# A change to a kernel

A Trainium2 kernel in raw Bass. Each change is traced through the code before it is run; then its result is given, and at the end why.

## The inputs

From the reference program:

~~~python
kernel_name = 'mk_cond_seq_d1_seqx_r2_fb3a59'
~~~

The reference program's inputs, by name, type and shape:

~~~text
x: float32 [4, 1024, 512]
cond_1024: float32 [4, 512]
mask_BxS_bk1: bool [4, 1024]
L0_cond_qkv_w: float32 [1536, 512]
L0_cond_qkv_b: float32 [1536]
L0_cond_proj_w: float32 [512, 512]
L0_cond_proj_b: float32 [512]
L0_cond_fc1_w: float32 [2048, 512]
L0_cond_fc1_b: float32 [2048]
L0_cond_fc2_w: float32 [512, 2048]
L0_cond_fc2_b: float32 [512]
L0_cond_ada_w: float32 [3072, 512]
L0_cond_ada_b: float32 [3072]
~~~

## The kernel

This version passes the check below. Parts that the changes do not touch are left out, as marked.

~~~python
from contextlib import ExitStack
import concourse.bass as bass
from concourse import mybir
F32 = mybir.dt.float32
F32R = mybir.dt.float32r
U8 = mybir.dt.uint8
ALU = mybir.AluOpType
ACT = mybir.ActivationFunctionType
AX_X = mybir.AxisListType.X
B, S, C = 4, 1024, 512
HEADS, HD, HIDDEN = 16, 32, 2048
EPS = 1e-6
P = 128
KT = C // P
TT = S // P
G = C // P
HG = HEADS // G
JT = HIDDEN // G // P
N = 512
HALVES = S // N
TILES = HG * TT
STACK = 3 * HD
MASK_ROW = STACK
MAX_ROW = STACK + 1
SCALE = HD ** -0.5
NEG = 1.0e9
QKV_W = 3 * KT * P
# ... lines 28 to 34 stand in the diff
SPREAD_AT = 7
# ... lines 36 to 49 stand in the diff
        if t == SPREAD_AT:
            units.append(("spread", 0))
        if with_proj and t in PROJ_AT:
            units.append(("proj", PROJ_AT.index(t)))
        units.append(("score", t))
    return units
# ... lines 56 to 62 stand in the diff
        def sem(name):
            return ctx.enter_context(nc.semaphore(name))
        w_qkv = sb("w_qkv", [P, QKV_W + 3])
        w_proj = sb("w_proj", [P, C])
        w_raw = sb("w_raw", [P, FC1_W + JT])
        w_hi = sb("w_hi", [P, FC1_W], F32R)
        w_lo = sb("w_lo", [P, FC1_W], F32R)
        fc1_bias = sb("fc1_bias", [P, JT])
        attn_acc = sb("attn_acc", [P, TT, C])
        x_next = sb("x_next", [P, TT, C])
        mlp_acc = sb("mlp_acc", [P, TT, C])
        h1 = sb("h1", [P, KT, S])
        q_st = sb("q_st", [P, HG, S], F32R)
        k_st = sb("k_st", [P, HG, S], F32R)
        v_tok = sb("v_tok", [P, TT, P])
        attn_ch = sb("attn_ch", [P, S])
        mask_u8 = sb("mask_u8", [P, S], U8)
        gate1 = sb("gate1", [P, C])
        gate2 = sb("gate2", [P, C])
        den_row = sb("den_row", [2 * HG, S], F32R)
        ident = sb("ident", [P, P])
        head_ones = sb("head_ones", [2 * HG, P])
        head_sel = sb("head_sel", [2 * HG, P], F32R)
        neg_max = sb("neg_max", [P, TILES])
        den = sb("den", [P, TILES])
        inv_den = sb("inv_den", [P, TILES])
        stat = sb("stat", [P, 4 * TILES])
        stat_t = sb("stat_t", [4 * TILES, P])
# ... lines 91 to 99 left out
        cond = sb("cond", [P, KT * B])
        silu = sb("silu", [P, KT * B])
        def in_turn(*layouts):
            made = []
            for layout in layouts:
                with ExitStack() as turn:
                    made.append([turn.enter_context(nc.sbuf_tensor(n, s, d)) for n, s, d in layout])
            return made
        (h2_hi, h2_lo), (ada_w,) = in_turn(
            [("h2_hi", [P, KT, S], F32R), ("h2_lo", [P, KT, S], F32R)],
            [("ada_w", [P, 4, KT, C], F32)],
        )
        ctx.enter_context(nc.sbuf_tensor("h2_region", [P, 2 * KT * S], F32))
        big = in_turn(
# ... lines 114 to 127 stand in the diff
        tail = ctx.enter_context(nc.psum_tensor("tail", [P, S], F32))
        consts_ready = sem("consts_ready")
        ident_zero = sem("ident_zero")
        stacks_primed = sem("stacks_primed")
        small_loaded = sem("small_loaded")
# ... lines 133 to 139 left out
        gates_stored = sem("gates_stored")
# ... lines 141 to 149 left out
        even_out = [sem("even1_out"), sem("even2_out")]
        odd_out = [sem("odd1_out"), sem("odd2_out")]
# ... lines 152 to 164 left out
        wqkv_loaded = sem("wqkv_loaded")
        wproj_loaded = sem("wproj_loaded")
        wq_scaled = sem("wq_scaled")
        qkv_full = sem("qkv_full")
        q_full_ready = sem("q_full_ready")
        k_full_ready = sem("k_full_ready")
        q_hi_ready = sem("q_hi_ready")
# ... lines 172 to 177 stand in the diff
        stack_loaded = sem("stack_loaded")
        score_full = sem("score_full")
        neg_max_ready = sem("neg_max_ready")
        exp_done = sem("exp_done")
# ... lines 182 to 191 left out
        attn_ready = sem("attn_ready")
# ... lines 193 to 198 left out
        gelu_ready = sem("gelu_ready")
        u_hi_ready = sem("u_hi_ready")
        u_ready = sem("u_ready")
        fc2_full = sem("fc2_full")
        fc2_added = sem("fc2_added")
        block = ctx.enter_context(nc.Block())
        def token_tiles(part):
            return slice(0, TT) if part is None else slice(part * TT // 2, (part + 1) * TT // 2)
        def row_block(dram, b):
            return dram[bass.ds(b, 1)].rearrange("o (t p) c -> p (o t) c", p=P)
        w2_hi = q_st[:, 0:HG // 2, :].rearrange("p h s -> p (h s)")
        w2_lo = q_st[:, HG // 2:HG, :].rearrange("p h s -> p (h s)")
        def norm_place(which, t):
            if which == 1 and t < TT // 2:
                return (tail, pair[0])[t // 2], (t % 2) * N
            return pair[1 + t % 2], (t // 2 % 2) * N
        def fc_weights(part, alone):
            return (w2_hi, w2_lo) if part and alone else (w_hi, w_lo)
        def place(units, what, i):
            return pair[units.index((what, i)) % 3]
        def at(dram, i):
# ... lines 220 to 234 left out
        def _(sp):
            sp.dma_start(cond[:, :], cond_t).then_inc(small_loaded, 16)
            sp.dma_start(ada_bias[:, :], ada_bt).then_inc(small_loaded, 16)
            sp.dma_start(gate_bias[:, :], ada_bg.broadcast_to((B, 2 * C))).then_inc(small_loaded, 16)
# ... lines 239 to 241 left out
            sp.dma_start(mask_u8[:, :], mask[0:1].broadcast_to((P, S))).then_inc(mask_loaded, 16)
            sp.dma_start(w_qkv[:, :], at(wqkv, 0)).then_inc(wqkv_loaded, 16)
# ... lines 244 to 248 left out
            sp.dma_start(w_proj[:, :], at(wproj, 0)).then_inc(wproj_loaded, 16)
            sp.dma_start(attn_acc[:, :, :], proj_b.broadcast_to((P, TT, C))).then_inc(acc_loaded, 16)
            sp.dma_start(w_raw[:, :], at(wfc1, 0)).then_inc(raw_loaded, 16)
            sp.dma_start(mlp_acc[:, :, :], fc2_b.broadcast_to((P, TT, C))).then_inc(mlp_acc_loaded, 16)
# ... lines 253 to 261 left out
            def load_fc2(m, g):
                sp.wait_ge(w_ready, 2 * m + 1)
                sp.dma_start(w_raw[:, 0:FC2_W], at(wfc2, g)).then_inc(raw_loaded, 16)
            def load_next_fc1(m, g):
                sp.wait_ge(w_ready, 2 * m + 2)
                sp.dma_start(w_raw[:, :], at(wfc1, g + 1 if not known(g, G - 1) else 0)).then_inc(raw_loaded, 16)
            def step(n, g, m, b, ln1=None, ln2=None, fin=None):
# ... lines 269 to 276 left out
                if ln1 is not None:
                    sp.dma_start(mask_u8[:, :], mask[bass.ds(ln1, 1)].broadcast_to((P, S))).then_inc(mask_loaded, 16)
                sp.wait_ge(v_ch_ready, HALVES * (n + 1))
                sp.dma_start(w_qkv[:, :], at(wqkv, g + 1)).then_inc(wqkv_loaded, 16)
# ... lines 281 to 290 left out
                if known(n, 0):
                    sp.wait_ge(gates_ready, 2)
                    sp.dma_start(gate_dram, gate_rows[:, :]).then_inc(gates_stored, 16)
                    sp.wait_ge(gates_stored, 16)
# ... lines 295 to 297 left out
                sp.dma_start(q_st[MAX_ROW:MAX_ROW + 2, :, :].bitcast(F32).rearrange("r h (t j) -> r (h t) j", j=P),
                             stat_t[0:2 * TILES, :]).then_inc(rows_loaded, 16)
                sp.dma_start(den_row[:, :].bitcast(F32).rearrange("h (t j) -> h t j", j=P),
                             stat_t[2 * TILES:4 * TILES, :]).then_inc(den_loaded, 16)
# ... lines 302 to 305 left out
                if fin is not None:
                    sp.wait_ge(final_ready, b)
                    sp.dma_start(row_block(out, fin), x_next[:, :, :]).then_inc(out_stored, 16)
                    sp.dma_start(mlp_acc[:, :, :], fc2_b.broadcast_to((P, TT, C))).then_inc(mlp_acc_loaded, 16)
# ... lines 310 to 313 left out
                if not known(g, 0):
                    sp.wait_ge(proj_full, TT * n)
                    sp.dma_start(w_proj[:, :], at(wproj, g)).then_inc(wproj_loaded, 16)
                if known(g, G - 1) and not last_batch:
                    sp.wait_ge(proj_full, TT * (n + 1))
                    sp.dma_start(w_proj[:, :], at(wproj, 0)).then_inc(wproj_loaded, 16)
# ... lines 320 to 322 left out
            with sp.Fori(0, G - 1) as g:
                m = g + (B - 1) * G
                sp.wait_ge(w_ready, 2 * m + 2)
                sp.dma_start(w_raw[:, :], at(wfc1, g + 1)).then_inc(raw_loaded, 16)
# ... lines 327 to 330 left out
            sp.wait_ge(wqkv_loaded, 16 * (B * G + 1))
# ... lines 332 to 337 left out
        def _(pool):
            nc.gpsimd.memset(ident[:, :], 0.0).then_inc(ident_zero, 1)
# ... lines 340 to 342 left out
            nc.gpsimd.affine_select(out=ident[:, :], in_=ident[:, :], compare_op=ALU.not_equal, fill=1.0,
                                    base=0, pattern=[[-1, P]], channel_multiplier=1).then_inc(consts_ready, 1)
# ... lines 345 to 351 left out
            nc.gpsimd.tensor_copy(head_sel[:, :], head_ones[:, :]).then_inc(consts_ready, 1)
            def split_low(part, m, alone=False):
                hi, lo = fc_weights(part, alone)
                pool.wait_ge(w_hi_ready, 2 * m + part + 1)
                for c in range(FC2_W // N):
                    cols = slice(c * N, (c + 1) * N)
                    done = nc.gpsimd.tensor_tensor(lo[:, cols], w_raw[:, cols], hi[:, cols].bitcast(F32), ALU.subtract)
                done.then_inc(w_ready, 1)
            def u_low(m):
                for i in range(JT * HALVES):
                    j, half = i % JT, i // JT
                    cols = slice(half * N, (half + 1) * N)
                    pool.wait_ge(u_hi_ready, JT * HALVES * m + i + 1)
                    nc.gpsimd.tensor_tensor(u_lo[:, j, cols], u_full[:, i % 4, :], u_hi[:, j, cols].bitcast(F32),
                                            ALU.subtract).then_inc(u_ready, 1)
            def h2_low(b, part):
                for t in range(TT)[token_tiles(part)]:
                    pool.wait_ge(h2_split, TT * b + t + 1)
                    cols = slice(t * P, (t + 1) * P)
                    nc.gpsimd.tensor_tensor(h2_lo[:, :, cols], attn_acc[:, t, :].rearrange("p (k c) -> p k c", c=P),
                                            h2_hi[:, :, cols].bitcast(F32), ALU.subtract).then_inc(h2_ready, 1)
            def step(n, g, m, b, ln1=None, ln2=None, fin=None):
# ... lines 374 to 376 left out
                nc.gpsimd.tensor_tensor(q_lo[:, :], qf[:, :], q_hi[:, :].bitcast(F32), ALU.subtract).then_inc(q_lo_ready, 1)
# ... lines 378 to 380 left out
                nc.gpsimd.tensor_tensor(k_lo[:, :], kf[:, :], k_hi[:, :].bitcast(F32), ALU.subtract).then_inc(k_lo_ready, 1)
# ... lines 382 to 398 left out
        def norm_evacuate(eng_is_act, which, b, t):
            for k in range(KT):
                src, o = norm_place(which, t)
                src = src[:, o + k * P:o + (k + 1) * P]
                dst = h1[:, k, t * P:(t + 1) * P] if which == 0 else attn_acc[:, t, k * P:(k + 1) * P]
                sh = mod[:, 2 * KT * which + k:2 * KT * which + k + 1]
                sc = mod[:, 2 * KT * which + KT + k:2 * KT * which + KT + k + 1]
                if eng_is_act:
                    done = nc.scalar.activation(dst, src, ACT.Identity, bias=sh, scale=sc)
                else:
                    done = nc.vector.tensor_scalar(dst, src, sc, sh, ALU.mult, ALU.add)
            done.then_inc((odd_out if t % 2 else even_out)[which], 1)
        @block.scalar
        def _(act):
            act.wait_ge(small_loaded, 48)
            nc.scalar.activation(silu[:, :], cond[:, :], ACT.Exp, scale=-1.0).then_inc(silu_exp, 1)
            def standard_deviation(which, b, part=None):
# ... lines 416 to 421 stand in the diff
                    evacuate(1, b, t)
                    act.wait_ge((odd_out if t % 2 else even_out)[1], TT // 2 * b + t // 2 + 1)
                    nc.scalar.activation(h2_hi[:, :, t * P:(t + 1) * P],
                                         attn_acc[:, t, :].rearrange("p (k c) -> p k c", c=P), ACT.Copy).then_inc(h2_split, 1)
            def gelus(m, src, ln1=None, ln2=None):
                for i in range(JT * HALVES):
                    j = i % JT
                    act.wait_ge(fc1_full, JT * HALVES * m + i + 1)
                    if i >= 4:
                        act.wait_ge(u_ready, JT * HALVES * m + i - 3)
                    nc.scalar.activation(u_full[:, i % 4, :], src[:, (i % 2) * N:(i % 2 + 1) * N], ACT.Gelu_apprx_tanh,
                                         bias=fc1_bias[:, j:j + 1]).then_inc(gelu_ready, 1)
# ... lines 434 to 446 left out
            def set_mask_rows(b):
                act.wait_ge(mask_loaded, 16 * (b + 1))
                act.wait_ge(stacks_primed, 1)
                row = mask_u8[MASK_ROW:MASK_ROW + 1, :].unsqueeze(1).broadcast_to((1, HG, S))
                nc.scalar.activation(k_st[MASK_ROW:MASK_ROW + 1, :, :], row, ACT.Copy, scale=NEG, bias=-NEG).then_inc(mask_rows, 1)
                nc.scalar.activation(q_st[MASK_ROW:MASK_ROW + 1, :, :], row, ACT.Copy).then_inc(mask_rows, 1)
            act.wait_ge(consts_ready, 2)
            standard_deviation(0, 0)
# ... lines 455 to 460 stand in the diff
                act.wait_ge(q_full_ready, HALVES * (n + 1))
                nc.scalar.activation(q_hi[:, :], qf[:, :], ACT.Copy).then_inc(q_hi_ready, 1)
                if ln2 is not None:
                    norm2_first_half(ln2)
                act.wait_ge(k_full_ready, HALVES * (n + 1))
                nc.scalar.activation(k_hi[:, :], kf[:, :], ACT.Copy).then_inc(k_hi_ready, 1)
                if ln1 is not None:
# ... lines 468 to 486 stand in the diff
                if m is not None:
                    act.wait_ge(fc2_full, TT * (m + 1))
                units = key_major_units(not known(g, 0))
                for t in range(TILES):
                    kt, h = t // HG, t % HG
                    act.wait_ge(score_t_full, TILES * n + t + 1)
                    if kt >= 2 and h == 0:
                        act.wait_ge(probs_used, HALVES * (TT * n + kt - 1))
                    nc.scalar.activation(probs[:, (kt % 2) * HG + h, :], place(units, "score", t)[:, :], ACT.Exp).then_inc(exp_done, 1)
# ... lines 496 to 501 left out
            with act.Fori(0, G - 1) as g:
                m = g + (B - 1) * G
                gelus(m, pair[0])
                act.wait_ge(fc2_full, TT * (m + 1))
                fc2_high(m + 1, alone=True)
            gelus(B * G - 1, pair[0])
        @block.vector
        def _(dve):
# ... lines 510 to 516 left out
            def modulation(which):
                vecs = slice(2 * KT * which, 2 * KT * (which + 1))
                for b in range(B):
                    last = nc.vector.tensor_tensor(mod_all[:, b, vecs],
                                                   tail[:, 0:NMOD * B].rearrange("p (f b) -> p b f", b=B)[:, b, vecs],
                                                   ada_bias[:, vecs], ALU.add)
                last.then_inc(mod_step, 1)
                dve.wait_ge(mod_step, 2 * which + 1)
                sc = mod_all[:, :, (2 * which + 1) * KT:(2 * which + 2) * KT]
                nc.vector.tensor_scalar(sc, sc, 1.0, None, ALU.add).then_inc(mod_step, 1)
                dve.wait_ge(mod_step, 2 * which + 2)
            def gate_row(row):
                nc.vector.tensor_tensor(gate_rows[:, row * C:(row + 1) * C], (tail[0:B, N:2 * N], pair[1][0:B, 0:N])[row],
                                        gate_bias[:, row * C:(row + 1) * C], ALU.add).then_inc(gates_ready, 1)
            def pick_mod(which, b):
                if not known(b, 0):
                    dve.wait_ge(even_out[which], TT // 2 * b)
                vecs = slice(2 * KT * which, 2 * KT * (which + 1))
                nc.vector.tensor_copy(mod[:, vecs], mod_all[:, bass.ds(b, 1), vecs].rearrange("p o f -> p (o f)")).then_inc(mod_ready[which], 1)
            def statistics(which, part=None):
                ts = range(TT)[token_tiles(part)]
                for t in ts:
                    last = nc.vector.bn_stats(bn6[:, t, :], x_next[:, t, :])
                last.then_inc(norm_step[which], 1)
            def normalize(which, b, dst, part=None):
                ts = token_tiles(part)
                index = b if part is None else 2 * b + part
                done = 3 * index
                for t in range(TT)[ts]:
                    last = nc.vector.bn_aggr(mean_var[:, t, :], bn6[:, t, :])
                last.then_inc(var_ready[which], 1)
                dve.wait_ge(std_ready[which], index + 1)
# ... lines 549 to 565 left out
            def evacuate2(b):
                dve.wait_ge(h2_split, TT * b + TT // 2)
                for t in range(TT // 2, TT):
                    if t % 2:
                        dve.wait_ge(norm_t[1], TT * b + t + 1)
                        norm_evacuate(False, 1, b, t)
                        dve.wait_ge(odd_out[1], TT // 2 * b + t // 2 + 1)
                    else:
                        dve.wait_ge(even_out[1], TT // 2 * b + t // 2 + 1)
                    nc.vector.tensor_copy(h2_hi[:, :, t * P:(t + 1) * P],
                                          attn_acc[:, t, :].rearrange("p (k c) -> p k c", c=P)).then_inc(h2_split, 1)
            def gate_sum(acc, gate, gated, part=None):
                for t in range(TT)[token_tiles(part)]:
                    last = nc.vector.tensor_tensor(acc[:, t, :], acc[:, t, :], gate[:, :], ALU.mult)
                last.then_inc(gated, 1)
            def add_residual(acc, ready, part=None):
                for t in range(TT)[token_tiles(part)]:
                    last = nc.vector.tensor_tensor(x_next[:, t, :], x_next[:, t, :], acc[:, t, :], ALU.add)
                if ready is not None:
                    last.then_inc(ready, 1)
            def scale_q_weights(n):
                dve.wait_ge(wqkv_loaded, 16 * n + 16)
                for cols in (slice(0, KT * P), slice(QKV_W, QKV_W + 1)):
                    nc.vector.tensor_scalar(w_qkv[:, cols], w_qkv[:, cols], SCALE, None, ALU.mult).then_inc(wq_scaled, 1)
# ... lines 590 to 600 left out
            def fc1_high(m):
                dve.wait_ge(raw_loaded, 32 * m + 16)
                for c in range(FC1_W // N):
                    cols = slice(c * N, (c + 1) * N)
                    nc.vector.tensor_copy(w_hi[:, cols], w_raw[:, cols])
                nc.vector.tensor_copy(fc1_bias[:, :], w_raw[:, FC1_W:FC1_W + JT]).then_inc(w_hi_ready, 1)
            def u_high(m, ln1=None):
                for i in range(JT * HALVES):
                    j, half = i % JT, i // JT
                    dve.wait_ge(gelu_ready, JT * HALVES * m + i + 1)
                    nc.vector.tensor_copy(u_hi[:, j, half * N:(half + 1) * N], u_full[:, i % 4, :]).then_inc(u_hi_ready, 1)
                    if ln1 is not None and i >= 2 and i % 2 == 0:
                        evacuate1(ln1, i - 1)
                if ln1 is not None:
                    evacuate1(ln1, TT - 1)
            def add_projection(tiles, n, b, src):
                dve.wait_ge(acc_loaded, 16 * (b + 1))
                for tt in tiles:
# ... lines 619 to 632 stand in the diff
            def step(n, g, m, b, ln1=None, ln2=None, fin=None):
                if m is not None:
                    fc1_high(m)
                if ln2 is not None:
                    dve.wait_ge(x_again, 32 * b)
# ... lines 638 to 640 left out
                mask_q_or_k(n, 0, qf, q_full_ready)
# ... lines 642 to 650 left out
                    dve.wait_ge(norm_step[0], 3 * ln1 + 1)
                    pick_mod(0, ln1)
                mask_q_or_k(n, 1, kf, k_full_ready)
                if ln1 is not None:
                    normalize(0, ln1, x_next)
# ... lines 656 to 662 stand in the diff
                    dve.wait_ge(ada_done, 3)
                    gate_row(0)
                    dve.wait_ge(ada_done, 6)
                    gate_row(1)
                    modulation(1)
                if ln1 is not None:
                    dve.wait_ge(mod_ready[0], ln1 + 1)
                    if m is None:
                        for t in range(1, TT, 2):
                            evacuate1(ln1, t)
                if m is not None:
# ... lines 674 to 682 stand in the diff
                dve.wait_ge(neg_max_ready, TILES * (n + 1))
                nc.vector.tensor_copy(stat[:, 0:TILES].bitcast(F32R), neg_max[:, :]).then_inc(stat_step, 1)
                dve.wait_ge(stat_step, 3 * n + 1)
                nc.vector.tensor_tensor(stat[:, TILES:2 * TILES], neg_max[:, :], stat[:, 0:TILES], ALU.subtract)
                dve.wait_ge(exp_done, 2 * TILES * n + TILES)
                nc.vector.reciprocal(inv_den[:, :], den[:, :]).then_inc(stat_step, 1)
                dve.wait_ge(stat_step, 3 * n + 2)
                nc.vector.tensor_copy(stat[:, 2 * TILES:3 * TILES].bitcast(F32R), inv_den[:, :]).then_inc(stat_step, 1)
                dve.wait_ge(stat_step, 3 * n + 3)
                nc.vector.tensor_tensor(stat[:, 3 * TILES:4 * TILES], inv_den[:, :], stat[:, 2 * TILES:3 * TILES],
# ... lines 693 to 704 stand in the diff
                    dve.wait_ge(fc2_added, TT * G * b)
                    gate_sum(mlp_acc, gate2, mlp_gated)
                units = key_major_units(not known(g, 0))
                dve.wait_ge(den_spread, n + 1)
                nc.vector.tensor_copy(den_bc[:, :], place(units, "spread", 0)[:, :]).then_inc(den_bc_ready, 1)
                if fin is not None:
                    dve.wait_ge(mlp_gated, b)
                    add_residual(mlp_acc, None, 0)
                for j in range(TT // 2):
                    if ("proj", j) in units:
                        add_projection((2 * j, 2 * j + 1), n - 1, b, place(units, "proj", j))
                    if j == 0 and fin is not None:
                        add_residual(mlp_acc, final_ready, 1)
                dve.wait_ge(den_bc_ready, n + 1)
                for half in range(HALVES):
                    cols = slice(half * N, (half + 1) * N)
                    dve.wait_ge(probs_used, HALVES * TT * n + HALVES * (TT - 1) + half + 1)
                    nc.vector.tensor_tensor(attn_ch[:, cols], tail[:, cols], den_bc[:, cols], ALU.mult).then_inc(attn_ready, 1)
                if known(g, G - 1):
                    for j in range(TT // 2):
                        add_projection((2 * j, 2 * j + 1), n, b, pair[PROJ_PAIR[j]])
# ... lines 726 to 735 left out
            evacuate2(B - 1)
            with dve.Fori(0, G - 1) as g:
                m = g + (B - 1) * G
                u_high(m)
# ... lines 740 to 750 stand in the diff
                nc.vector.tensor_tensor(x_next[:, tt, :], x_next[:, tt, :], mlp_acc[:, tt, :], ALU.add).then_inc(final_ready, 1)
        @block.tensor
        def _(pe):
            pe.wait_ge(silu_ready, 1)
            sl = silu[:, :].rearrange("p (k b) -> p k b", b=B)
            def modulate_chunk(i):
                pe.wait_ge(ada_loaded[i], 16)
                if i in (2, 5):
                    dst = tail[0:B, N:2 * N] if i == 2 else pair[1][0:B, 0:N]
                    for k in range(KT):
                        last = nc.tensor.matmul(dst, sl[:, k, :], ada_w[:, i % 4, k, :], start=k == 0, stop=k == KT - 1)
                else:
                    for f in range(KT):
                        col = ((i if i < 2 else i - 1) * KT + f) * B
                        for k in range(KT):
                            last = nc.tensor.matmul(tail[:, col:col + B], ada_w[:, i % 4, k, f * P:(f + 1) * P], sl[:, k, :],
                                                    start=k == 0, stop=k == KT - 1)
                last.then_inc(ada_done, 1)
            def transpose_tile(which, b, t):
                src = x_next if which == 0 else attn_acc
                dst, o = norm_place(which, t)
                pe.wait_ge(norm_ready[which], TT * b + t + 1)
                if which == 0 and t >= 4:
                    out_sem = odd_out if t % 2 else even_out
                    pe.wait_ge(out_sem[which], TT // 2 * b + t // 2 - 1)
# ... lines 776 to 786 stand in the diff
                    pe.wait_ge(gelu_ready, JT * HALVES * m + i - 1)
                dst = out[:, (i % 2) * N:(i % 2 + 1) * N]
                for a, (w, h) in enumerate(((w_lo, h2_hi), (w_hi, h2_lo), (w_hi, h2_hi))):
                    for k in range(KT):
                        last = nc.tensor.matmul(dst, w[:, (k * JT + j) * P:(k * JT + j + 1) * P], h[:, k, half * N:(half + 1) * N],
                                                start=a == 0 and k == 0, stop=a == 2 and k == KT - 1)
# ... lines 793 to 802 stand in the diff
                    if tt == TT // 2:
# ... lines 804 to 813 stand in the diff
            def fc2(m, tt):
                for term in range(3):
                    fc2_piece(m, tt, term)
            def fc2_alone(m):
                pe.wait_ge(fc2_added, TT * m)
                pe.wait_ge(w_ready, 2 * m + 2)
                pe.wait_ge(u_hi_ready, JT * HALVES * (m + 1))
# ... lines 821 to 864 stand in the diff
                        modulate_chunk(i)
                    pe.wait_ge(mod_step, 4)
                    pe.wait_ge(gates_ready, 2)
                if m is not None:
# ... lines 869 to 874 stand in the diff
                            pe.wait_ge(h2_ready, TT * b)
                        fc1(m, i)
# ... lines 877 to 887 stand in the diff
                    if ln is not None:
                        pe.wait_ge(even_out[which], TT // 2 * ln + TT // 2)
# ... lines 890 to 902 stand in the diff
                        last = nc.tensor.matmul(pair[t % 3][:, half * N:(half + 1) * N], q_st[0:MAX_ROW, h, qt * P:(qt + 1) * P],
                                                k_st[0:MAX_ROW, h, half * N:(half + 1) * N], start=True, stop=True)
                    last.then_inc(score_full, 1)
                if m is not None:
                    for tt in range(FC2_INSIDE, TT - 2):
                        fc2(m, tt)
                pe.wait_ge(stat_ready, n + 1)
                nc.tensor.transpose(pair[2][:, 0:P], stat[:, :], ident[:, :]).then_inc(stat_turned, 1)
                if m is not None:
                    fc2(m, TT - 2)
                    fc2(m, TT - 1)
                pe.wait_ge(rows_loaded, 16 * (n + 1))
                pe.wait_ge(stat_t_ready, n + 1)
                def weigh(kt, half):
                    if half == 0:
                        pe.wait_ge(exp_done, 2 * TILES * n + TILES + HG * (kt + 1))
                    for h in range(HG):
                        last = nc.tensor.matmul(tail[h * HD:(h + 1) * HD, half * N:(half + 1) * N],
                                                v_tok[:, kt, h * HD:(h + 1) * HD],
                                                probs[:, (kt % 2) * HG + h, half * N:(half + 1) * N],
                                                start=kt == 0, stop=kt == TT - 1)
# ... lines 924 to 931 stand in the diff
                        before, prev = units[p - 3]
                        if before == "score":
                            pe.wait_ge(exp_done, 2 * TILES * n + TILES + prev + 1)
                        elif before == "spread":
# ... lines 936 to 938 left out
                    dst = pair[p % 3]
                    if what == "score":
                        kt, h = i // HG, i % HG
                        for half in range(HALVES):
                            last = nc.tensor.matmul(dst[:, half * N:(half + 1) * N], k_st[0:MAX_ROW + 2, h, kt * P:(kt + 1) * P],
                                                    q_st[0:MAX_ROW + 2, h, half * N:(half + 1) * N], start=True, stop=True)
                        last.then_inc(score_t_full, 1)
                        if h in WEIGH_AFTER and kt:
                            weigh(kt - 1, WEIGH_AFTER.index(h))
                    elif what == "spread":
                        pe.wait_ge(den_loaded, 16 * (n + 1))
                        for half in range(HALVES):
                            last = nc.tensor.matmul(dst[:, half * N:(half + 1) * N], head_sel[:, :], den_row[:, half * N:(half + 1) * N],
                                                    start=True, stop=True)
                        last.then_inc(den_spread, 1)
# ... lines 954 to 957 left out
                for half in range(HALVES):
                    weigh(TT - 1, half)
                if known(g, G - 1):
                    pe.wait_ge(wproj_loaded, 16 * (n + 1))
                    for i in range(TT // 2):
                        if i == 3:
                            pe.wait_ge(proj_added, TT * n + 2 * 2)
                        project(n, (2 * i, 2 * i + 1), pair[PROJ_PAIR[i]])
# ... lines 966 to 969 left out
            def fc1_alone(m, tiles):
                for i in tiles:
                    fc1(m, i, pair[0])
# ... lines 973 to 975 left out
            fc1_alone(m, range(JT))
            pe.wait_ge(h2_ready, TT * B)
            fc1_alone(m, range(JT, JT * HALVES))
            fc2_alone(m)
            with pe.Fori(1, G) as g:
                m = g + (B - 1) * G
                pe.wait_ge(w_ready, 2 * m + 1)
                fc1_alone(m, range(JT * HALVES))
                fc2_alone(m)
def kernel(x, cond_1024, mask_BxS_bk1, L0_cond_qkv_w, L0_cond_qkv_b, L0_cond_proj_w, L0_cond_proj_b,
# ... lines 986 to 993 left out
    qkv = np.asarray(L0_cond_qkv_w).reshape(3, G, P, KT, P).transpose(1, 4, 0, 3, 2).reshape(G, P, QKV_W)
    qkv_b = np.asarray(L0_cond_qkv_b).reshape(3, G, P).transpose(1, 2, 0)
    fc1 = np.asarray(L0_cond_fc1_w).reshape(G, JT * P, KT, P).transpose(0, 3, 2, 1).reshape(G, P, FC1_W)
    fc1_b = np.asarray(L0_cond_fc1_b).reshape(G, JT, P).transpose(0, 2, 1)
    fc2 = np.asarray(L0_cond_fc2_w).reshape(C, G, JT, P).transpose(1, 3, 2, 0).reshape(G, P, FC2_W)
# ... lines 999 to 1020 left out
~~~

## The check

Each version is built for the chip and then run in the instruction-level simulator with its race detector on. The run must end, and the outputs must be finite and agree with the reference within bounds. A version can fail by a data race, a semaphore race, a deadlock, NaN or inf, wrong values, a read of memory that it has not written, or a refusal by the build. The simulator fills memory that was never written with NaN and refuses most reads of bytes that still belong to an earlier tile.

## Change 1, to the kernel above

~~~diff
--- before.py
+++ after.py
@@ -28,7 +28,7 @@
 FC1_W = KT * JT * P
 FC2_W = JT * C
 NMOD = 4 * KT
-FC2_FIRST = 2
+FILL_FIRST = 2
 FC2_INSIDE = 4
 PROJ_PAIR = (0, 1, 2, 1)
 WEIGH_AFTER = (1, 3)
@@ -36,14 +36,18 @@
 PROJ_AT = (9, 13, 17, 21)
 def known(index, value):
     return isinstance(index, int) and index == value
-def fc2_schedule():
-    pieces, adds = {}, {}
-    for i in range(3 * FC2_INSIDE):
-        t = FC2_FIRST + i * (TILES - FC2_FIRST) // (3 * FC2_INSIDE)
-        pieces.setdefault(t, []).append((i // 3, i % 3))
-        if i % 3 == 2:
-            adds[min(t + 1, TILES - 1)] = i // 3
-    return pieces, adds
+def fillers(with_mlp):
+    units = [("fc2", 0), ("v", 0), ("fc2", 1), ("v", 1)] + [("fc2", tt) for tt in range(2, FC2_INSIDE)]
+    units = [u for u in units if with_mlp or u[0] == "v"]
+    pieces = [(what, i, p) for what, i in units for p in range(3 if what == "fc2" else KT)]
+    at, due = {}, {}
+    for index, (what, i, p) in enumerate(pieces):
+        t = FILL_FIRST + index * (TILES - FILL_FIRST) // len(pieces)
+        at.setdefault(t, []).append((what, i, p))
+        due[(what, i)] = min(t + 1, TILES - 1)
+    return at, {t: [u for u in units if due[u] == t] for t in due.values()}
+def fc2_half(tt):
+    return 0 if tt < 2 else tt % 2
 def key_major_units(with_proj):
     units = []
     for t in range(TILES):
@@ -56,7 +60,6 @@
 def block_kernel(nc, x, cond_t, mask, wqkv, wproj, wfc1, wfc2, proj_b, fc2_b, ada_wt, ada_bt, ada_bg, out):
     x1_dram = nc.dram_tensor("x1_dram", (B, S, C), F32, kind="Internal").ap()
     gate_dram = nc.dram_tensor("gate_dram", (B, 2 * C), F32, kind="Internal").ap()
-    fc2_pieces, fc2_adds = fc2_schedule()
     with ExitStack() as ctx:
         def sb(name, shape, dt=F32):
             return ctx.enter_context(nc.sbuf_tensor(name, shape, dt))
@@ -114,14 +117,14 @@
             [("u_hi", [P, JT, S], F32R), ("u_lo", [P, JT, S], F32R)],
             [("probs", [P, 2 * HG, S], F32)],
             [("qf", [P, S], F32), ("kf", [P, S], F32), ("q_hi", [P, S], F32R), ("q_lo", [P, S], F32R),
-             ("k_hi", [P, S], F32R), ("k_lo", [P, S], F32R), ("v_ch", [P, S], F32)],
+             ("k_hi", [P, S], F32R), ("k_lo", [P, S], F32R)],
         )
-        (u_hi, u_lo), (probs,), (qf, kf, q_hi, q_lo, k_hi, k_lo, v_ch) = big
+        (u_hi, u_lo), (probs,), (qf, kf, q_hi, q_lo, k_hi, k_lo) = big
         ctx.enter_context(nc.sbuf_tensor("big_region", [P, 2 * HG * S], F32))
-        (gate_bias, gate_rows), (u_full,), (den_bc,) = in_turn(
+        (gate_bias, gate_rows), (u_full,), (den_bc, v_ch) = in_turn(
             [("gate_bias", [B, 2 * C], F32), ("gate_rows", [B, 2 * C], F32)],
             [("u_full", [P, 4, N], F32)],
-            [("den_bc", [P, S], F32)],
+            [("den_bc", [P, S], F32), ("v_ch", [P, S], F32)],
         )
         ctx.enter_context(nc.sbuf_tensor("small_region", [P, 2 * S], F32))
         pair = [ctx.enter_context(nc.psum_tensor(f"pair{i}", [P, S], F32)) for i in range(3)]
@@ -172,6 +175,7 @@
         k_hi_ready = sem("k_hi_ready")
         q_lo_ready = sem("q_lo_ready")
         k_lo_ready = sem("k_lo_ready")
+        v_full = sem("v_full")
         v_ch_ready = sem("v_ch_ready")
         v_t = sem("v_t")
         v_ready = sem("v_ready")
@@ -416,6 +420,10 @@
                 ts = token_tiles(part)
                 act.wait_ge(var_ready[which], b + 1 if part is None else 2 * b + part + 1)
                 nc.scalar.activation(std[:, ts], mean_var[:, ts, 1], ACT.Sqrt, bias=eps_col[:, 0:1]).then_inc(std_ready[which], 1)
+            def v_out(n, half):
+                act.wait_ge(v_full, HALVES * n + half + 1)
+                nc.scalar.activation(v_ch[:, half * N:(half + 1) * N], tail[:, N:2 * N], ACT.Identity,
+                                     bias=w_qkv[:, QKV_W + 2:QKV_W + 3]).then_inc(v_ch_ready, 1)
             def norm2_first_half(b):
                 standard_deviation(1, b, 0)
                 for t in range(TT // 2):
@@ -455,6 +463,8 @@
             set_mask_rows(0)
             for t in range(0, TT, 2):
                 evacuate(0, 0, t)
+            for half in range(HALVES):
+                v_out(0, half)
             def step(n, g, m, b, ln1=None, ln2=None, fin=None):
                 if ln2 is not None:
                     set_mask_rows(b)
@@ -468,19 +478,24 @@
                     standard_deviation(0, ln1)
                 if ln2 is not None:
                     standard_deviation(1, ln2, 1)
-                for half in range(HALVES):
-                    cols = slice(half * N, (half + 1) * N)
-                    act.wait_ge(qkv_full, 3 * HALVES * n + 2 * HALVES + half + 1)
-                    nc.scalar.activation(v_ch[:, cols], pair[2][:, cols], ACT.Identity,
-                                         bias=w_qkv[:, QKV_W + 2:QKV_W + 3]).then_inc(v_ch_ready, 1)
                 if ln1 is not None and m is None:
                     for t in range(0, TT, 2):
                         evacuate(0, ln1, t)
                 if m is not None:
                     act.wait_ge(attn_ready, HALVES * n)
+                    act.wait_ge(v_t, n + 1)
                     gelus(m, tail, ln1, ln2)
                     fc2_high(m)
+                more = not (known(b, B - 1) and known(g, G - 1))
+                due = fillers(m is not None)[1]
+                if known(n, 0):
+                    act.wait_ge(gates_stored, 16)
+                if m is not None and more:
+                    act.wait_ge(u_ready, JT * HALVES * (m + 1))
                 for t in range(TILES):
+                    for what, half in due.get(t, ()):
+                        if what == "v" and more:
+                            v_out(n + 1, half)
                     act.wait_ge(neg_max_ready, TILES * n + t + 1)
                     nc.scalar.activation(pair[t % 3][:, :], pair[t % 3][:, :], ACT.Exp, bias=neg_max[:, t:t + 1],
                                          accum_out=den[:, t:t + 1]).then_inc(exp_done, 1)
@@ -619,14 +634,14 @@
                     dve.wait_ge(proj_full, TT * n + tt + 1)
                     nc.vector.tensor_tensor(attn_acc[:, tt, :], src[:, (tt % 2) * N:(tt % 2 + 1) * N],
                                             attn_acc[:, tt, :], ALU.add).then_inc(proj_added, 1)
-            def fc2_add(m, tt):
+            def fc2_add(m, tt, half):
                 dve.wait_ge(fc2_full, TT * m + tt + 1)
-                nc.vector.tensor_tensor(mlp_acc[:, tt, :], tail[:, (tt % 2) * N:(tt % 2 + 1) * N], mlp_acc[:, tt, :],
+                nc.vector.tensor_tensor(mlp_acc[:, tt, :], tail[:, half * N:(half + 1) * N], mlp_acc[:, tt, :],
                                         ALU.add).then_inc(fc2_added, 1)
             def mask_q_or_k(n, i, dst, ready):
                 for half in range(HALVES):
                     cols = slice(half * N, (half + 1) * N)
-                    dve.wait_ge(qkv_full, 3 * HALVES * n + HALVES * i + half + 1)
+                    dve.wait_ge(qkv_full, 2 * HALVES * n + HALVES * i + half + 1)
                     nc.vector.scalar_tensor_tensor(out=dst[:, cols], in0=pair[i][:, cols],
                                                    scalar=w_qkv[:, QKV_W + i:QKV_W + i + 1], in1=mask_u8[:, cols],
                                                    op0=ALU.add, op1=ALU.mult).then_inc(ready, 1)
@@ -656,7 +671,7 @@
                 if ln2 is not None:
                     normalize(1, ln2, attn_acc, 1)
                 dve.wait_ge(v_t, n + 1)
-                nc.vector.tensor_copy(v_tok[:, :, :].rearrange("p t c -> p (t c)"), pair[0][:, :]).then_inc(v_ready, 1)
+                nc.vector.tensor_copy(v_tok[:, :, :].rearrange("p t c -> p (t c)"), pair[2][:, :]).then_inc(v_ready, 1)
                 if ln2 is not None:
                     evacuate2(ln2)
                 if known(n, 0):
@@ -674,9 +689,11 @@
                     dve.wait_ge(stack_loaded, 16 * 6 * HG * (n + 1))
                     u_high(m, ln1)
                     dve.wait_ge(mlp_acc_loaded, 16 * b)
+                due = fillers(m is not None)[1]
                 for t in range(TILES):
-                    if m is not None and t in fc2_adds:
-                        fc2_add(m, fc2_adds[t])
+                    for what, tt in due.get(t, ()):
+                        if what == "fc2":
+                            fc2_add(m, tt, fc2_half(tt))
                     dve.wait_ge(score_full, TILES * n + t + 1)
                     nc.vector.tensor_reduce(neg_max[:, t:t + 1], pair[t % 3][:, :], AX_X, ALU.max,
                                             negate=True).then_inc(neg_max_ready, 1)
@@ -693,12 +710,12 @@
                                         ALU.subtract).then_inc(stat_ready, 1)
                 if m is not None:
                     for tt in range(FC2_INSIDE, TT - 2):
-                        fc2_add(m, tt)
+                        fc2_add(m, tt, fc2_half(tt))
                 dve.wait_ge(stat_turned, n + 1)
                 nc.vector.tensor_copy(stat_t[:, :], pair[2][:, 0:P]).then_inc(stat_t_ready, 1)
                 if m is not None:
-                    fc2_add(m, TT - 2)
-                    fc2_add(m, TT - 1)
+                    fc2_add(m, TT - 2, 0)
+                    fc2_add(m, TT - 1, 1)
                 scale_q_weights(n + 1)
                 if fin is not None:
                     dve.wait_ge(x1_again, 32 * b)
@@ -740,11 +757,11 @@
                 dve.wait_ge(fc1_full, JT * HALVES * (m + 1))
                 fc1_high(m + 1)
                 for tt in range(TT):
-                    fc2_add(m, tt)
+                    fc2_add(m, tt, tt % 2)
             u_high(B * G - 1)
             dve.wait_ge(x1_again, 32 * (B - 1) + 16)
             for tt in range(TT):
-                fc2_add(B * G - 1, tt)
+                fc2_add(B * G - 1, tt, tt % 2)
                 dve.wait_ge(fc2_added, TT * (B * G - 1) + tt + 1)
                 nc.vector.tensor_tensor(mlp_acc[:, tt, :], mlp_acc[:, tt, :], gate2[:, :], ALU.mult).then_inc(mlp_gated, 1)
                 dve.wait_ge(mlp_gated, B + tt)
@@ -776,11 +793,6 @@
                 for k in range(KT):
                     last = nc.tensor.transpose(dst[:, o + k * P:o + (k + 1) * P], src[:, t, k * P:(k + 1) * P], ident[:, :])
                 last.then_inc(norm_t[which], 1)
-            modulate_chunk(0)
-            modulate_chunk(1)
-            pe.wait_ge(consts_ready, 2)
-            for t in range(TT):
-                transpose_tile(0, 0, t)
             def fc1(m, i, out=tail):
                 j, half = i % JT, i // JT
                 if i >= 2:
@@ -793,10 +805,12 @@
                 last.then_inc(fc1_full, 1)
             def fc2_piece(m, tt, term):
                 if term == 0:
-                    if tt >= 2:
+                    if tt == 0:
+                        pe.wait_ge(gelu_ready, JT * HALVES * (m + 1))
+                    elif tt <= 2:
+                        pe.wait_ge(fc2_added, TT * m + tt)
+                    elif tt != 3:
                         pe.wait_ge(fc2_added, TT * m + tt - 1)
-                    else:
-                        pe.wait_ge(gelu_ready, JT * HALVES * (m + 1))
                     if tt == 0:
                         pe.wait_ge(u_ready, JT * HALVES * m + JT)
                         pe.wait_ge(w_hi_ready, 2 * m + 2)
@@ -804,10 +818,19 @@
                         pe.wait_ge(u_ready, JT * HALVES * (m + 1))
                 if tt == 0 and term == 2:
                     pe.wait_ge(w_ready, 2 * m + 2)
-                fc2_term(tt, term, *((u_lo, w_hi), (u_hi, w_hi), (u_hi, w_lo))[term])
-            def fc2_term(tt, term, u, w):
+                fc2_term(tt, term, *((u_lo, w_hi), (u_hi, w_hi), (u_hi, w_lo))[term], fc2_half(tt))
+            def v_piece(n, half, k):
+                if k == 0:
+                    pe.wait_ge(wqkv_loaded, 16 * (n + 1))
+                    if half:
+                        pe.wait_ge(v_ch_ready, HALVES * n + 1)
+                last = nc.tensor.matmul(tail[:, N:2 * N], w_qkv[:, (2 * KT + k) * P:(2 * KT + k + 1) * P],
+                                        h1[:, k, half * N:(half + 1) * N], start=k == 0, stop=k == KT - 1)
+                if k == KT - 1:
+                    last.then_inc(v_full, 1)
+            def fc2_term(tt, term, u, w, half):
                 for j in range(JT):
-                    last = nc.tensor.matmul(tail[:, (tt % 2) * N:(tt % 2 + 1) * N], u[:, j, tt * P:(tt + 1) * P],
+                    last = nc.tensor.matmul(tail[:, half * N:(half + 1) * N], u[:, j, tt * P:(tt + 1) * P],
                                             w[:, j * C:(j + 1) * C], start=term == 0 and j == 0, stop=term == 2 and j == JT - 1)
                 if term == 2:
                     last.then_inc(fc2_full, 1)
@@ -821,44 +844,52 @@
                 for tt in range(TT):
                     if tt >= 2:
                         pe.wait_ge(fc2_added, TT * m + tt - 1)
-                    fc2_term(tt, 0, u_hi, w2_hi)
-                    fc2_term(tt, 1, u_hi, w2_lo)
+                    fc2_term(tt, 0, u_hi, w2_hi, tt % 2)
+                    fc2_term(tt, 1, u_hi, w2_lo, tt % 2)
                     if tt == 0:
                         pe.wait_ge(u_ready, JT * HALVES * (m + 1))
-                    fc2_term(tt, 2, u_lo, w2_hi)
+                    fc2_term(tt, 2, u_lo, w2_hi, tt % 2)
             def project(n, tiles, dst):
                 for tt in tiles:
                     pe.wait_ge(attn_ready, HALVES * n + tt // (TT // HALVES) + 1)
                     nc.tensor.matmul(dst[:, (tt % 2) * N:(tt % 2 + 1) * N], attn_ch[:, tt * P:(tt + 1) * P],
                                      w_proj[:, :], start=True, stop=True).then_inc(proj_full, 1)
+            modulate_chunk(0)
+            modulate_chunk(1)
+            pe.wait_ge(consts_ready, 2)
+            for t in range(TT):
+                transpose_tile(0, 0, t)
+            pe.wait_ge(even_out[0], TT // 2)
+            pe.wait_ge(odd_out[0], TT // 2)
+            for half in range(HALVES):
+                for k in range(KT):
+                    v_piece(0, half, k)
             def step(n, g, m, b, ln1=None, ln2=None, fin=None):
                 pe.wait_ge(wq_scaled, 2 * n + 2)
                 pe.wait_ge(even_out[0], TT // 2 * (b + 1))
                 pe.wait_ge(odd_out[0], TT // 2 * (b + 1))
-                for i in range(3):
+                for i in range(2):
                     if i == 1 and ln2 is not None:
                         pe.wait_ge(proj_added, TT * G * b)
-                    if i == 2 and ln2 is not None:
-                        pe.wait_ge(attn_ready, HALVES * n)
-                        pe.wait_ge(q_full_ready, HALVES * (n + 1))
-                        for t in range(TT // 2):
-                            transpose_tile(1, ln2, t)
                     for half in range(HALVES):
                         for k in range(KT):
                             last = nc.tensor.matmul(pair[i][:, half * N:(half + 1) * N], w_qkv[:, (i * KT + k) * P:(i * KT + k + 1) * P],
                                                     h1[:, k, half * N:(half + 1) * N], start=k == 0, stop=k == KT - 1)
                         last.then_inc(qkv_full, 1)
-                if ln2 is not None:
+                pe.wait_ge(v_ch_ready, HALVES * (n + 1))
+                for t in range(TT):
+                    last = nc.tensor.transpose(pair[2][:, t * P:(t + 1) * P], v_ch[:, t * P:(t + 1) * P], ident[:, :])
+                last.then_inc(v_t, 1)
+                if ln2 is not None:
+                    pe.wait_ge(attn_ready, HALVES * n)
+                    pe.wait_ge(q_full_ready, HALVES * (n + 1))
+                    for t in range(TT // 2):
+                        transpose_tile(1, ln2, t)
                     pe.wait_ge(h2_ready, TT * ln2 + TT // 2)
                 if m is not None:
                     pe.wait_ge(w_ready, 2 * m + 1)
                     pe.wait_ge(attn_ready, HALVES * n)
                     fc1(m, 0)
-                pe.wait_ge(v_ch_ready, HALVES * (n + 1))
-                pe.wait_ge(q_full_ready, HALVES * (n + 1))
-                for t in range(TT):
-                    last = nc.tensor.transpose(pair[0][:, t * P:(t + 1) * P], v_ch[:, t * P:(t + 1) * P], ident[:, :])
-                last.then_inc(v_t, 1)
                 if known(n, 0):
                     pe.wait_ge(mod_step, 2)
                     for i in range(2, 6):
@@ -869,6 +900,7 @@
                     for i in range(1, JT * HALVES):
                         if ln2 is not None and i == 1:
                             pe.wait_ge(k_full_ready, HALVES * (n + 1))
+                            pe.wait_ge(v_ready, n + 1)
                             for t in range(TT // 2, TT):
                                 transpose_tile(1, ln2, t)
                         if ln2 is not None and i == JT:
@@ -877,11 +909,13 @@
                         if ln1 is not None:
                             if i == 1:
                                 pe.wait_ge(k_full_ready, HALVES * (n + 1))
+                                pe.wait_ge(v_ready, n + 1)
                             transpose_tile(0, ln1, i - 1)
                     if ln1 is not None:
                         transpose_tile(0, ln1, TT - 1)
                 elif ln1 is not None:
                     pe.wait_ge(k_full_ready, HALVES * (n + 1))
+                    pe.wait_ge(v_ready, n + 1)
                     for t in range(TT):
                         transpose_tile(0, ln1, t)
                 for which, ln in ((0, ln1), (1, ln2)):
@@ -890,13 +924,22 @@
                         pe.wait_ge(odd_out[which], TT // 2 * ln + TT // 2)
                 pe.wait_ge(stack_loaded, 16 * 6 * HG * (n + 1))
                 pe.wait_ge(mask_rows, 2 * (b + 1))
+                pe.wait_ge(q_full_ready, HALVES * (n + 1))
+                pe.wait_ge(k_full_ready, HALVES * (n + 1))
                 pe.wait_ge(v_ready, n + 1)
-                pe.wait_ge(k_full_ready, HALVES * (n + 1))
+                more = not (known(b, B - 1) and known(g, G - 1))
+                at = fillers(m is not None)[0]
+                if m is None and not known(g, 0):
+                    pe.wait_ge(attn_ready, HALVES * n)
                 for t in range(TILES):
                     h, qt = t // TT, t % TT
-                    if m is not None:
-                        for tt, term in fc2_pieces.get(t, ()):
-                            fc2_piece(m, tt, term)
+                    for what, i, piece in at.get(t, ()):
+                        if what == "fc2":
+                            if i == 3 and piece == 0 and more:
+                                pe.wait_ge(v_ch_ready, HALVES * (n + 2))
+                            fc2_piece(m, i, piece)
+                        elif more:
+                            v_piece(n + 1, i, piece)
                     if t >= 3:
                         pe.wait_ge(exp_done, 2 * TILES * n + t - 2)
                     for half in range(HALVES):
@@ -924,8 +967,8 @@
                     last.then_inc(probs_used, 1)
                 if m is not None:
                     pe.wait_ge(fc2_added, TT * (m + 1))
-                elif not known(g, 0):
-                    pe.wait_ge(attn_ready, HALVES * n)
+                else:
+                    pe.wait_ge(v_ch_ready, HALVES * (n + 2))
                 units = key_major_units(not known(g, 0))
                 for p, (what, i) in enumerate(units):
                     if p >= 3:
~~~

### Trace

**1. The diff by hunk.**
- `FILL_FIRST`, `fillers`, `fc2_half`: new schedule mixing fc2 pieces with v matmul pieces among the scores.
- `v_ch` leaves `big` and sits behind `den_bc` in `small_region`.
- New semaphore `v_full`; ACT `v_out` reads `tail[:, N:2*N]` and increments `v_ch_ready`. V for step n+1 is made in step n, and v for 0 in the prologue.
- ACT waits for `v_t`, `gates_stored` and `u_ready`. DVE `qkv_full` counts go from 3 to 2 per step, and `v_tok` is read from `pair[2]`.
- PE: `fc2_piece` waits, `v_piece`, a qkv loop of 2, v transposes into `pair[2]` right after q/k, moved `q_full_ready`/`k_full_ready`/`v_ready` waits, and a `v_ch_ready` wait before the key-major part.

**2. Schedule.** With the MLP there are 3+4+3+4+3+3 = 20 pieces, at t = 2 + index*30//20. fc2 0 runs at 2,3,5 (due 6), v 0 at 6,8,9,11 (due 12), fc2 1 at 12,14,15 (due 16), v 1 at 17,18,20,21 (due 22), fc2 2 at 23,24,26 (due 27) and fc2 3 at 27,29,30 (due 31). Without it, the 8 pieces fall at 2,5,9,13,17,20,24,28, due 14 and 29. Each unit's due tile follows its last piece.

**3. Does tail half 0 get overwritten early?** fc2 0, 1, 2 share it. tt=1 waits `fc2_added` 8m+1 and tt=2 waits 8m+2. tt=4 waits 8m+3, which covers tt=2. tt=0 waits for every gelu to have read tail. Half 0 is ordered.

**4. And half 1?** v 0 follows the gelu wait in PE order. v 1 waits `v_ch_ready` 2(n+1)+1, fc2 3 waits 2(n+2), and fc2 5 waits `fc2_added` 8m+4, which covers tt=3. In batch 0, `attn_ready` 2n guards the first v piece for g>0, and `gates_ready` 2 guards it for n=0. The key-major part waits `v_ch_ready` 2(n+2) there. Both halves close.

**5. The new home of `v_ch`.** `small_region` is 8192 bytes per partition: `den_bc` 0-4095, `v_ch` 4096-8191, which also holds `gate_rows` (partitions 0-3) and `u_full` slots 2 and 3. Gelus wait `v_t` n+1 before writing `u_full`. `v_out(n+1)` waits `u_ready` 8(m+1), written JT*HALVES in the code, and Pool's reads follow DVE's through `u_hi_ready`. `gate_row` runs after DVE's `v_t` wait, and `v_out(1)` after `gates_stored` 16. Nobody overlaps.

**6. Deadlock?** At n=0 the prologue v pieces wait `wqkv_loaded` 16 and `v_ch_ready` 1; ACT reaches `v_out(0, 0)` after its evacuations, which need only earlier PE transposes. In a middle MLP step PE at t=17 needs ACT's work at t=12, which needs scores 0 to 11 only. PE at t=27 needs ACT's t=22. No cycle appears.

**7. The `w_qkv` reload.** SP's `sp.wait_ge(v_ch_ready, HALVES * (n + 1))` used to follow the q/k matmuls, and is now met a step early. Is the reload still behind the q/k reads? The mask reload just above it has no wait of its own, so its guard must lie in the left-out lines before it. They are not printed, so this point is not decided here.

**8. `h1`.** In a step with `ln1`, h1 is rewritten after q/k in PE order, and v(n+1) follows PE's waits on `even_out[0]`/`odd_out[0]` for `ln1`. Closed.

**9. `pair[2]`.** The v transposes follow the previous `weigh(TT - 1, half)`, whose `exp_done` wait covers every exp read, and after a last group `proj_added` TT*G*b. The later transposes into `pair[1 + t % 2]` carry the added `v_ready` with `k_full_ready`. Closed.

**10. What went with the removed block?** In step n the old PE waited `v_ch_ready` 2(n+1) after q/k. ACT incremented it after `act.wait_ge(k_full_ready, HALVES * (n + 1))` and the `k_hi` copy that followed, so it also carried DVE's reads of `pair[0]` and `pair[1]`. Now `v_ch_ready` 2 at n=0 is reached from the prologue's `v_out(0, half)`, before step 0 has any k. Also, `pe.wait_ge(q_full_ready, ...)` moved to just before the scores.

**11. Who relied on it?** At n=0, with m and ln2 None, PE goes from k matmuls (`pair[1]`) to v transposes (`pair[2]`), then `pe.wait_ge(mod_step, 2)`, then `modulate_chunk(2..5)`. Chunk 5 writes `pair[1][0:B, 0:N]`, bank 0 of pair[1], partitions 0-3. DVE reads that same bank in `mask_q_or_k(n, 1, kf, k_full_ready)` for half 0.

**12. Does anything else order them?** `mod_step` 2 comes from `modulation(0)`, whose tail columns are chunks 0 and 1; chunk 2 waits for that value, so it precedes step 0's later work and says nothing of k. `modulate_chunk` itself waits only `ada_loaded[i]`; the issue of that load is not printed, and nothing visible ties it to `k_full_ready`. PE's `gates_ready` 2 and `mod_step` 4 waits come after chunk 5. `k_full_ready` is first awaited by PE before scores or norm transposes, later still. DVE's `v_t` wait orders DVE behind PE, the wrong direction. PE and DVE are separate queues, and the Trainium skill's PSUM page says a TensorE write and a VectorE read of one bank and quadrant must be guarded by a semaphore. Chunks 2 to 4 may take long enough in time, but no semaphore makes them do so.

**13. Weighing.** Spaces, counts and the filler order hold. The first fault is the unordered pair in step 0: chunk 5 of the PE against DVE's masked k read in `pair[1]`, left bare when v moved ahead a step. Step 7's reload would be a second of the same kind if unguarded. The forecast is a data race; the remaining chance of passing rests on the unprinted `ada_loaded` issue.

Verdict before the run: it fails with a data race (chance of passing: 24 in 100).

### Result

The version failed with a data race.

~~~text
PsumBankConflict: PSUM bank conflict (core 0): PE WRITE(pair1) and the earlier DVE READ(pair1) both use PSUM bank 2, partitions 0-31, and nothing orders them: the earlier instruction is DVE instruction #57 and engine PE is only synchronized with DVE instructions through #54.
Prior Instruction I-3689 : DVE TensorScalarPtr wait:S[qkv_full]>=3 out=[dt.float32@kf_set:[[1024, 128], [1, 512]]] in=[dt.float32@pair1_set:[[1024, 128], [1, 512]], dt.float32@w_qkv_set+1537:[[1539, 128], [1, 1]], dt.uint8@mask_u8_set:[[1024, 128], [1, 512]]] op0=AluOpType.add reverse0=False op1=AluOpType.mult reverse1=False apply_transpose=False is_tensor_scalar_addr=False is_scalar_tensor_tensor=True is_tensor_tensor_scan=False negate_second_output=False  update:S[k_full_ready]++1
Current Instruction I-6536 :  PE Matmult wait:S[ada_loaded5]>=16 out=[dt.float32@pair1_set:[[1024, 4], [1, 512]]] in=[dt.float32@ada_w_set+2048:[[8192, 128], [1, 512]], dt.float32@silu_set:[[16, 128], [1, 4]]] start_tensor_calc=True stop_tensor_calc=False tile_size=(128, 32) tile_position=(0, 0) 
~~~

## Trying a fix

Steps 10 to 12 found it. The current write is PE's first matmul of chunk 5, waiting only `ada_loaded5` 16; the prior read, DVE #57 at `qkv_full` 3, is half 0 of `mask_q_or_k(n, 1, kf, k_full_ready)`. PE knows DVE through #54 only. The removed `v_ch_ready` route must be replaced by `k_full_ready` 2.

~~~diff
--- before.py
+++ after.py
@@ -893,4 +893,5 @@
                 if known(n, 0):
                     pe.wait_ge(mod_step, 2)
+                    pe.wait_ge(k_full_ready, HALVES * (n + 1))
                     for i in range(2, 6):
                         modulate_chunk(i)
~~~

At n=0 the count is 2, reached after both DVE reads of `pair[1]`, so chunk 5 follows them. DVE needs only the q/k matmuls and loaded data for those reads, not chunks 2 to 5, so no cycle appears. The other printed writes to `pair[0]` and `pair[1]` carry their q or k wait. The remaining risk is the `w_qkv` reload of step 7, whose guard is likely in left-out lines, or another hidden fault. Chance of passing: 83 in 100.

The patched version passed the check.

The run confirms that `k_full_ready` 2 at n=0 orders chunk 5 after both DVE reads, with no deadlock and no hidden fault in the check; the patched version was not run on a chip. It cures the fault, though with slightly more order than needed: chunks 2 to 4, which write only `tail`, are also held until the k masking has ended. By the printed code a wait just before chunk 5 would suffice; that form was not run. The early v work stays.

## Why change 1 failed

The deciding rule is the message's and that of the Trainium skill's PSUM page: accesses by two engines to one bank and quadrant need a semaphore. Before the change, PE's `v_ch_ready` wait carried the k reads. By that page a real overlap raises `PSUM_COLLISION` and mostly returns wrong read data. On a chip. a write landing first would also corrupt k, though whether chunks 2 to 4 usually delay chunk 5 enough is not run.

The trace in hindsight. Steps 10 to 12 decided it.

Step 6 is false in "which need only earlier PE transposes": `norm_evacuate` also reads `mod`, which DVE writes in `pick_mod`. Its finding of no cycle is unharmed. Step 1 is loose in "from 3 to 2 per step": the code goes from `3 * HALVES` to `2 * HALVES`, which is 6 to 4 per step.

Step 7 rested on left-out lines: it inferred a guard for the mask reload and left the `w_qkv` reload undecided. The patched version leaves that reload as it was and passes, so the check has no complaint about it; the second fault that step 13 held possible is not shown. The message also settles step 12's doubt: the `ada_loaded5` wait did not order the pair.

To carry over. When a producer is moved a step earlier, list every access that the waits on its semaphore had ordered through the producing engine's queue, and check that each later access that conflicts with one of them, in SBUF or in PSUM (there by bank and quadrant), is still ordered by some route, including one-time work such as the first step's modulation chunks.
